# A change to a kernel

A Trainium2 kernel in raw Bass. Each change is traced through the code before it is run; then its result is given, and at the end why.

## The inputs

From the reference program:

~~~python
kernel_name = 'mk_gnn_resnorm_d4_gnn_r64_44fae6'
~~~

The reference program's inputs, by name, type and shape:

~~~text
x: float32 [50000, 128]
src: int32 [12500]
dst: int32 [12500]
edge_attr_128: float32 [12500, 128]
edge_attr_16: float32 [12500, 16]
L0_gnn_W1: float32 [256, 128]
L0_gnn_b1: float32 [256]
L0_gnn_W2: float32 [128, 256]
L0_gnn_b2: float32 [128]
L1_gnn_W1: float32 [128, 128]
L1_gnn_b1: float32 [128]
L1_gnn_W2: float32 [128, 128]
L1_gnn_b2: float32 [128]
L2_gnn_W: float32 [128, 128]
L2_gnn_att_src: float32 [128]
L2_gnn_att_dst: float32 [128]
L2_gnn_bias: float32 [128]
L2_gnn_gamma: float32 [128]
L2_gnn_beta: float32 [128]
L3_gnn_W_in_w: float32 [128, 128]
L3_gnn_W_in_b: float32 [128]
L3_gnn_W_upd_w: float32 [256, 128]
L3_gnn_W_upd_b: float32 [128]
L3_gnn_W_out_w: float32 [128, 128]
L3_gnn_W_out_b: float32 [128]
L3_gnn_ln1_g: float32 [128]
L3_gnn_ln1_b: float32 [128]
L3_gnn_ln2_g: float32 [128]
L3_gnn_ln2_b: float32 [128]
L3_gnn_ffn1_w: float32 [128, 512]
L3_gnn_ffn1_b: float32 [512]
L3_gnn_ffn2_w: float32 [512, 128]
L3_gnn_ffn2_b: float32 [128]
~~~

## The kernel

This version passes the check below. Parts that the changes do not touch are left out, as marked.

~~~python
from contextlib import ExitStack
import concourse.bass as bass
from concourse import mybir
F32 = mybir.dt.float32
BF16 = mybir.dt.bfloat16
I32 = mybir.dt.int32
ALU = mybir.AluOpType
ACT = mybir.ActivationFunctionType
P = 128
TILES = 4
GROUP = TILES * P
NODES = 50000
# ... lines 13 to 30 left out
        self.slot = offset % ring
# ... lines 32 to 37 left out
    def item(self, lag):
        it = Item(self.turn, self.offset - lag, self.ring)
        if isinstance(it.n, int) and not 0 <= it.n < self.count:
            return None
        return it
# ... lines 43 to 52 left out
def need(engine, sem, item, back=0):
    value = item.n + 1 - back
    if not isinstance(value, int) or value > 0:
        engine.wait_ge(sem, value)
def need_dma(engine, sems, item, back=0, dmas=1):
    value = (item.turn + 1 - back) * (16 * dmas)
    if not isinstance(value, int) or value > 0:
        engine.wait_ge(sems[item.slot], value)
# ... lines 61 to 101 left out
        self.ve, self.sem, self.base, self.n = ve, sem, base, 0
# ... lines 103 to 113 left out
        link(ve.scalar_tensor_tensor(out=y, in0=t, scalar=1.5, in1=y, op0=ALU.add, op1=ALU.mult))
NORM_LINKS = 8 + RSQRT_LINKS + 1
class Norms:
# ... lines 117 to 128 left out
    def take(self, ve, step, which, buf, chain):
        for j in range(TILES):
            last = ve.bn_stats(self.stats[step.offset % 2][:, which * TILES + j, :], tile(buf, j))
            if j < TILES - 1:
                next(chain, None)
        return last
    def chain(self, ve, step, measured):
        if isinstance(step.i, int) and step.i > self.last:
            return
        for sem, item in measured:
# ... lines 139 to 157 left out
        ve.scalar_tensor_tensor(out=v, in0=d, scalar=P / 4.0, in1=v, op0=ALU.mult, op1=ALU.add).then_inc(self.sem, 1)
# ... lines 159 to 183 left out
        ve.scalar_tensor_tensor(out=shift, in0=mean, scalar=-1.0, in1=rstd, op0=ALU.mult, op1=ALU.mult)\
# ... lines 185 to 206 left out
def edge_rows(table, item, first=NPAD):
    return table[bass.ds(item.n * GROUP + first, GROUP), :].rearrange("(j p) d -> p j d", p=P)
def as_tiles(buf):
    return buf[:, :].rearrange("p (j d) -> p j d", j=TILES)
def wide(buf, half):
    return buf[:, :, half * P:(half + 1) * P]
# ... lines 213 to 308 left out
def map_phase(nc, sh, dram):
    with ExitStack() as stack:
        s = Scope(nc, stack, "map")
        R = 4
# ... lines 313 to 315 left out
        with nc.Block() as block:
            @block.gpsimd
            def _(pool):
                def scatter(step):
                    it = step.item(0)
                    need_dma(pool, scattered, it, 1, TILES)
# ... lines 322 to 354 left out
def dense_front_phase(nc, sh, dram):
    with ExitStack() as stack:
        s = Scope(nc, stack, "fr")
        R = 4
# ... lines 359 to 365 left out
        norms = Norms(s, 2, GROUPS - 1 + NORM2)
        LOOK_KEEP = 2
        ends = (("src", sh.src_cols, sh.src_map), ("dst", sh.dst_cols, sh.dst_map))
# ... lines 369 to 380 left out
        with nc.Block() as block:
            @block.sync
            def _(sp):
                def step(st):
                    if it := st.item(0):
                        need(sp, q["x_T"], it, R)
                        need(sp, q["xb_done"], it, R)
                        sp.dma_start(as_tiles(xin[it.slot]), node_rows(dram.x, it)).then_inc(x_loaded[it.slot], 16)
                    if it := Step(st.turn, st.offset, R, ECOLS).item(LOOK_KEEP):
                        need_dma(sp, x_landed, it, 0, 2)
                        sp.dma_start(dram.x_ends[bass.ds(it.n * P, P), :].rearrange("p (k d) -> p k d", k=2),
                                     x_ends[it.slot][:, :, :]).then_inc(x_ends_stored[it.slot], 16)
                    if it := st.item(MM2):
                        need(sp, q["h2_out"], it)
                        sp.dma_start(node_rows(dram.h2, it), as_tiles(h2[it.slot])).then_inc(h2_stored[it.slot], 16)
                    if it := st.item(NORM1):
                        need(sp, q["x1_done"], it)
                        sp.dma_start(node_rows(dram.x1, it), as_tiles(x1[it.slot])).then_inc(x1_stored[it.slot], 16)
                    if it := st.item(MMH):
                        need(sp, q["x2_done"], it)
                        need(sp, q["h_out"], it)
                        sp.dma_start(node_rows(dram.x2h, it), x2h[it.slot][:, :, :]).then_inc(x2h_stored[it.slot], 16)
# ... lines 403 to 408 left out
            def _(pool):
                def step(st):
                    if it := st.item(MM1):
                        need_dma(pool, x_loaded, it)
# ... lines 413 to 421 left out
                    if it := tiles.item(LOOK_KEEP):
                        need_dma(pool, looked, it, 0, 2)
                        need_dma(pool, x_landed, it, 0, 2)
                        for e, _, kept in ends:
                            last = pool.tensor_copy(kept[:, bass.ds(it.n, 1), :],
                                                    looked_up[e][it.slot][:, :].rearrange("p (a t) -> p a t", a=1))
                        last.then_inc(look_kept, 1)
                    if it := tiles.item(0):
                        need(pool, look_kept, it, R)
                        need_dma(pool, x_ends_stored, it, 1)
# ... lines 432 to 445 left out
            def _(pe):
                def step(st):
# ... lines 448 to 462 left out
                    if it := st.item(T_X):
                        need_dma(pe, x_loaded, it)
# ... lines 465 to 481 left out
                    if it := st.item(T_X2):
# ... lines 483 to 486 left out
                        for j in range(TILES):
                            last = pe.transpose(tile(bT, j), wide(x2h[it.slot], 0)[:, j, :], sh.ident[:, :])
# ... lines 489 to 491 left out
            def _(act):
                def step(st):
# ... lines 494 to 499 left out
                    if it := st.item(MM2):
                        need(act, q["mm2"], it)
                        need_dma(act, h2_stored, it, 1)
# ... lines 503 to 517 left out
                    if it := st.item(MMH):
                        need(act, q["mmh"], it)
                        need(act, q["summed"], it, 2)
                        act.activation(wide(x2h[it.slot], 1), as_tiles(bH), ACT.Copy).then_inc(q["h_out"], 1)
# ... lines 522 to 526 left out
                    if it := st.item(NORM2):
                        norms.ready(act, st)
                        need_dma(act, x2h_stored, it, 1)
                        need(act, q["summed"], it, R)
                        for j in range(TILES):
                            _, rstd, shift = norms.columns(st, 1, j)
                            last = act.activation(wide(x2h[it.slot], 0)[:, j, :], tile(pre2[it.slot], j), ACT.Identity,
# ... lines 534 to 537 left out
            def _(ve):
                norms.prepare(ve)
                def step(st):
                    chain = norms.chain(ve, st, [(q["meas2"], st.item(MM4 + 1)), (q["meas1"], st.item(MM2 + 1))])
                    if it := st.item(SUM):
# ... lines 543 to 545 left out
                        for j in range(TILES):
                            alone = sh.alone[:, bass.ds(it.n * TILES + j, 1)]
                            ve.scalar_tensor_tensor(out=sh.sum1[:, j, :], in0=wide(x2h[it.slot], 1)[:, j, :],
                                                    scalar=alone, in1=sh.sum1[:, j, :], op0=ALU.mult, op1=ALU.add)
                            next(chain, None)
# ... lines 551 to 553 left out
                            if j < TILES - 1:
                                next(chain, None)
                        last.then_inc(q["summed"], 1)
                        next(chain, None)
                    if it := st.item(MM2):
# ... lines 559 to 563 left out
                        next(chain, None)
                        need(ve, q["pre1_done"], it)
                        norms.take(ve, st, 0, pre1[it.slot], chain).then_inc(q["meas1"], 1)
                    if it := st.item(MM4):
# ... lines 568 to 572 left out
                        next(chain, None)
                        need(ve, q["pre2_done"], it)
                        norms.take(ve, st, 1, pre2[it.slot], chain).then_inc(q["meas2"], 1)
                    for _ in chain:
                        pass
                    if it := st.item(NORM1):
                        norms.ready(ve, st)
                        need_dma(ve, x1_stored, it, 1)
# ... lines 581 to 591 left out
class Gathers:
# ... lines 593 to 598 left out
    def issue(self, pool, it):
        pool.tensor_copy(self.idx[it.slot][:, :], self.columns[:, bass.ds(it.n * TILES, TILES)])\
            .then_inc(self.copied, 1)
        need_apart(pool, self.started, self.copied, it)
        for j in range(TILES):
            pool.indirect_dma_start(self.rows[it.slot][:, j, :], None, self.table,
                                    bass.IndirectOffsetOnAxis(ap=self.idx[it.slot][:, j:j + 1], axis=0))\
                .then_inc(self.landed[it.slot], 16)
    def wait(self, engine, it, back=0):
        need_dma(engine, self.landed, it, back, TILES)
# ... lines 609 to 617 left out
def edge_gcn1_phase(nc, sh, dram):
    with ExitStack() as stack:
        s = Scope(nc, stack, "e1")
        R = 4
# ... lines 622 to 629 left out
        q = {n: s.sem(n) for n in ["scaled", "src_T", "summed", "sum_T", "v_done", "u_done", "u_T", "uT_out", "mm1",
                                   "relu1", "mm2", "h2_out", "xob_done"]}
        with nc.Block() as block:
            @block.sync
            def _(sp):
                def step(st):
                    if it := st.item(0):
                        need(sp, q["scaled"], it, R)
                        need(sp, q["v_done"], it, R)
                        need(sp, q["xob_done"], it, R)
                        sp.dma_start(ends[it.slot][:, :, :], edge_rows(dram.x_ends, it, 0))\
                          .then_inc(ends_loaded[it.slot], 16)
                    if it := st.item(SCALE):
                        need(sp, q["xob_done"], it)
                        sp.dma_start(edge_rows(dram.x_own, it, 0), as_tiles(xob[it.slot])).then_inc(xob_stored[it.slot], 16)
                    if it := st.item(MM2):
                        need(sp, q["h2_out"], it)
                        sp.dma_start(edge_rows(dram.h2, it), as_tiles(h2s[it.slot])).then_inc(h2_stored[it.slot], 16)
# ... lines 648 to 652 left out
            def _(pool):
                def step(st):
                    if it := st.item(SCALE):
                        need_dma(pool, ends_loaded, it)
                        need_dma(pool, xob_stored, it, 1)
                        pool.tensor_tensor(as_tiles(xob[it.slot]), wide(ends[it.slot], 1), as_tiles(sh.b2_4), ALU.add)\
                            .then_inc(q["xob_done"], 1)
                run_steps(pool, CHUNKS, LAGS, R, step)
            @block.vector
            def _(ve):
                def step(st):
                    if it := st.item(SCALE):
                        need_dma(ve, ends_loaded, it)
                        need(ve, q["src_T"], it, 2)
                        for j in range(TILES):
                            last = ve.tensor_scalar(tile(scaled[it.slot], j), wide(ends[it.slot], 0)[:, j, :],
                                                    column(sh.src_root, it, j), None, ALU.mult)
                        last.then_inc(q["scaled"], 1)
                    if it := st.item(T_SRC):
                        need(ve, q["src_T"], it)
                        need(ve, q["sum_T"], it, 2)
                        need(ve, q["summed"], it, 1)
                        segment_sum(ve, it, sums, sh.same[:, bass.ds(it.n * GROUP, GROUP)], bS[:, :])\
                            .then_inc(q["summed"], 1)
                    if it := st.item(T_SUM):
                        need(ve, q["sum_T"], it)
                        need(ve, q["u_done"], it, 2)
                        for j in range(TILES):
                            last = ve.scalar_tensor_tensor(out=tile(v[it.slot], j), in0=wide(ends[it.slot], 1)[:, j, :],
                                                           scalar=column(sh.dst_root, it, j), in1=tile(bA, j),
                                                           op0=ALU.mult, op1=ALU.add)
                        last.then_inc(q["v_done"], 1)
                run_steps(ve, CHUNKS, LAGS, R, step)
            @block.scalar
            def _(act):
                def step(st):
# ... lines 689 to 698 left out
                    if it := st.item(MM2):
                        act.wait_ge(sh.started, 1)
                        need(act, q["mm2"], it)
                        need_dma(act, h2_stored, it, 1)
# ... lines 703 to 706 left out
                    if it := st.item(T_SUM):
# ... lines 708 to 712 left out
                        last.then_inc(q["u_done"], 1)
                run_steps(act, CHUNKS, LAGS, R, step)
            @block.tensor
            def _(pe):
                def step(st):
                    if it := st.item(MM1):
                        need(pe, q["uT_out"], it)
                        need(pe, q["relu1"], it, 1)
                        pe.matmul(bMa[:, :], mat["L0_W1a"], uT[it.slot][:, :], start=True, stop=True)
                        pe.matmul(bMb[:, :], mat["L0_W1b"], uT[it.slot][:, :], start=True, stop=True)\
                          .then_inc(q["mm1"], 1)
                    if it := st.item(T_SRC):
                        need(pe, q["scaled"], it)
                        need(pe, q["summed"], it, 1)
                        transpose4(pe, bS, scaled[it.slot], sh.ident[:, :]).then_inc(q["src_T"], 1)
                    if it := st.item(T_SUM):
                        need(pe, q["summed"], it)
                        need(pe, q["v_done"], it, 1)
                        transpose4(pe, bA, sums[it.slot], sh.ident[:, :]).then_inc(q["sum_T"], 1)
                    if it := st.item(T_U):
                        need(pe, q["u_done"], it)
                        need(pe, q["uT_out"], it, 1)
                        transpose4(pe, bU, u[it.slot], sh.ident[:, :]).then_inc(q["u_T"], 1)
                    if it := st.item(MM2):
                        need(pe, q["relu1"], it)
                        need(pe, q["h2_out"], it, 1)
                        product_nm(pe, bH, [(r1a[it.slot], mat["L0_W2a"]), (r1b[it.slot], mat["L0_W2b"])])\
                            .then_inc(q["mm2"], 1)
                run_steps(pe, CHUNKS, LAGS, R, step)
def edge_gcn2_phase(nc, sh, dram):
    with ExitStack() as stack:
        s = Scope(nc, stack, "e2")
        R = 4
        T_SRC, T_SUM, NORM = 1, 2, 3
        LAGS = NORM
        src = Gathers(s, sh.started, "src", dram.h2, sh.src_row, P, R)
        xob, h2o, x1, pre = (s.ring(n, R) for n in ("xob", "h2o", "x1", "pre"))
        sums, w = (s.pair(n, R) for n in ("sums", "w"))
        norms = Norms(s, 1, CHUNKS - 1 + NORM)
# ... lines 752 to 754 left out
        with nc.Block() as block:
            @block.gpsimd
            def _(pool):
                def step(st):
                    if it := st.item(0):
                        need(pool, q["src_T"], it, R)
                        src.issue(pool, it)
                run_steps(pool, CHUNKS, LAGS, R, step)
            @block.sync
            def _(sp):
                def step(st):
                    if it := st.item(0):
                        need(sp, q["pre_done"], it, R)
                        sp.dma_start(as_tiles(xob[it.slot]), edge_rows(dram.x_own, it, 0)).then_inc(own_loaded[it.slot], 16)
                        sp.dma_start(as_tiles(h2o[it.slot]), edge_rows(dram.h2, it)).then_inc(own_loaded[it.slot], 16)
                    if it := st.item(NORM):
                        need(sp, q["x1_done"], it)
                        sp.dma_start(edge_rows(dram.x1, it), as_tiles(x1[it.slot])).then_inc(x1_stored[it.slot], 16)
# ... lines 773 to 776 left out
            def _(pe):
                def step(st):
                    if it := st.item(T_SUM):
                        need(pe, q["summed"], it)
                        need(pe, q["w_done"], it, 1)
                        transpose4(pe, bA, sums[it.slot], sh.ident[:, :]).then_inc(q["sum_T"], 1)
                    if it := st.item(T_SRC):
                        src.wait(pe, it)
                        need(pe, q["summed"], it, 1)
                        transpose4(pe, bS, flat(src.rows[it.slot]), sh.ident[:, :]).then_inc(q["src_T"], 1)
                run_steps(pe, CHUNKS, LAGS, R, step)
            @block.vector
            def _(ve):
                norms.prepare(ve)
                def step(st):
# ... lines 792 to 794 left out
                    next(chain, None)
                    if it := st.item(T_SUM):
                        need(ve, q["sum_T"], it)
                        need_dma(ve, own_loaded, it, 0, 2)
                        ve.tensor_tensor(w[it.slot][:, :], bA[:, :], h2o[it.slot][:, :], ALU.add)\
                          .then_inc(q["w_done"], 1)
                        next(chain, None)
                        need(ve, q["w_done"], it)
                        need(ve, q["x1_done"], it, R)
                        for j in range(TILES):
# ... lines 805 to 807 left out
                            if j < TILES - 1:
                                next(chain, None)
                        last.then_inc(q["pre_done"], 1)
                        next(chain, None)
                        need(ve, q["pre_done"], it)
                        norms.take(ve, st, 0, pre[it.slot], chain).then_inc(q["meas"], 1)
# ... lines 814 to 823 left out
            def _(act):
                def step(st):
                    if it := st.item(NORM):
                        norms.ready(act, st)
                        need_dma(act, x1_stored, it, 1)
                        norms.apply_scalar(act, st, 0, x1[it.slot], pre[it.slot]).then_inc(q["x1_done"], 1)
                run_steps(act, CHUNKS, LAGS, R, step)
def edge_gine_phase(nc, sh, dram):
    with ExitStack() as stack:
        s = Scope(nc, stack, "e3")
        R = 4
# ... lines 835 to 837 left out
        src = Gathers(s, sh.started, "src", dram.x1, sh.src_row, P, R)
# ... lines 839 to 842 left out
        norms = Norms(s, 1, CHUNKS - 1 + NORM)
        bS, bO, bE, bF, bT, bH = (s.bank(n) for n in ("S", "O", "E", "F", "T", "H"))
        loaded, stored = s.sems("ld", R), s.sems("st", R)
        q = {n: s.sem(n) for n in ["msg", "msg_relu", "src_T", "own_T", "x1b_done", "summed", "u_done", "mm3", "relu3",
                                   "mm4", "pre_done", "meas", "x2_done", "x2_T", "x2T_out", "mmh", "h_out"]}
        with nc.Block() as block:
            @block.gpsimd
            def _(pool):
                def step(st):
                    if it := st.item(0):
                        need(pool, q["msg"], it, R)
                        src.issue(pool, it)
                    if it := st.item(T_IN):
                        need_dma(pool, loaded, it, 0, 2)
                        need(pool, q["pre_done"], it, R)
                        pool.tensor_tensor(x1b[it.slot][:, :], x1o[it.slot][:, :], sh.l1b2_4[:, :], ALU.add)\
                            .then_inc(q["x1b_done"], 1)
                run_steps(pool, CHUNKS, LAGS, R, step)
            @block.sync
            def _(sp):
                def step(st):
                    if it := st.item(0):
                        need(sp, q["msg"], it, R)
                        need(sp, q["own_T"], it, R)
                        need(sp, q["x1b_done"], it, R)
                        sp.dma_start(as_tiles(ea[it.slot]), edge_rows(dram.edge_attr, it, 0)).then_inc(loaded[it.slot], 16)
                        sp.dma_start(as_tiles(x1o[it.slot]), edge_rows(dram.x1, it)).then_inc(loaded[it.slot], 16)
                    if it := st.item(MMH):
                        need(sp, q["x2_done"], it)
                        need(sp, q["h_out"], it)
                        sp.dma_start(edge_rows(dram.x2h, it), x2h[it.slot][:, :, :]).then_inc(stored[it.slot], 16)
# ... lines 874 to 877 left out
            def _(pe):
                def step(st):
                    if it := st.item(T_IN):
# ... lines 881 to 883 left out
                        need_dma(pe, loaded, it, 0, 2)
                        need(pe, q["u_done"], it, 1)
# ... lines 886 to 894 left out
                    if it := st.item(MM3):
                        need(pe, q["u_done"], it)
# ... lines 897 to 899 left out
                    if it := st.item(T_X2):
                        need(pe, q["x2_done"], it)
                        need(pe, q["x2T_out"], it, 1)
                        for j in range(TILES):
                            last = pe.transpose(tile(bT, j), wide(x2h[it.slot], 0)[:, j, :], sh.ident[:, :])
# ... lines 905 to 907 left out
            def _(ve):
                norms.prepare(ve)
                def step(st):
# ... lines 911 to 913 left out
                    next(chain, None)
                    if it := st.item(MSG):
                        src.wait(ve, it)
                        need_dma(ve, loaded, it, 0, 2)
                        need(ve, q["src_T"], it, 2)
                        ve.tensor_tensor(msg[it.slot][:, :], flat(src.rows[it.slot]), ea[it.slot][:, :], ALU.add)\
                          .then_inc(q["msg"], 1)
                        next(chain, None)
                    if it := st.item(T_IN):
                        need(ve, q["src_T"], it)
                        need(ve, q["summed"], it, 1)
                        need(ve, q["u_done"], it, 2)
                        segment_sum(ve, it, sums, sh.same[:, bass.ds(it.n * GROUP, GROUP)], bS[:, :])\
                            .then_inc(q["summed"], 1)
                        next(chain, None)
# ... lines 929 to 931 left out
                        ve.tensor_tensor(uT[it.slot][:, :], bO[:, :], sums[it.slot][:, :], ALU.add)\
                          .then_inc(q["u_done"], 1)
                        next(chain, None)
                    if it := st.item(MM4):
# ... lines 936 to 940 left out
                        next(chain, None)
                        need(ve, q["pre_done"], it)
                        norms.take(ve, st, 0, pre[it.slot], chain).then_inc(q["meas"], 1)
# ... lines 944 to 947 left out
            def _(act):
                def step(st):
                    if it := st.item(MSG):
                        need(act, q["msg"], it)
                        act.activation(msg[it.slot][:, :], msg[it.slot][:, :], ACT.Relu).then_inc(q["msg_relu"], 1)
                    if it := st.item(MMH):
                        need(act, q["mmh"], it)
                        act.activation(wide(x2h[it.slot], 1), as_tiles(bH), ACT.Copy).then_inc(q["h_out"], 1)
                    if it := st.item(MM3):
                        need(act, q["mm3"], it)
                        need(act, q["mm4"], it, 2)
                        act.activation(r3[it.slot][:, :], bE[:, :], ACT.Relu, bias=vcol["L1_b1"])\
                           .then_inc(q["relu3"], 1)
                    if it := st.item(T_X2):
                        need(act, q["x2_T"], it)
                        need(act, q["mmh"], it, 2)
                        act.activation(x2T[it.slot][:, :], bT[:, :], ACT.Copy).then_inc(q["x2T_out"], 1)
                    if it := st.item(NORM):
                        norms.ready(act, st)
                        need_dma(act, stored, it, 1)
                        for j in range(TILES):
                            _, rstd, shift = norms.columns(st, 0, j)
                            last = act.activation(wide(x2h[it.slot], 0)[:, j, :], tile(pre[it.slot], j), ACT.Identity,
                                                  bias=shift, scale=rstd)
                        last.then_inc(q["x2_done"], 1)
                run_steps(act, CHUNKS, LAGS, R, step)
def edge_gat_phase(nc, sh, dram):
    with ExitStack() as stack:
        s = Scope(nc, stack, "e4")
        R = 4
        T_IN, LOGIT, MAXIMUM, EXPONENT, SUMS, T_OUT, SUM = 1, 2, 3, 4, 5, 6, 7
        LAGS = SUM
        src = Gathers(s, sh.started, "src", dram.x2h, sh.src_row, 2 * P, 2)
# ... lines 981 to 986 left out
        bS, bD, bZ, bZs, bN, bL = (s.bank(n) for n in ("S", "D", "Z", "Zs", "N", "L"))
# ... lines 988 to 994 left out
        with nc.Block() as block:
            @block.gpsimd
            def _(pool):
                def step(st):
                    if it := st.item(SUMS):
                        need(pool, q["c_exp"], it)
                        pool.tensor_tensor(c[it.slot][:, :], c[it.slot][:, :], sh.same[:, bass.ds(it.n * GROUP, GROUP)],
                                           ALU.mult).then_inc(q["c_done"], 1)
                        need(pool, q["ws_exp"], it)
                        need(pool, q["num_T"], it, 2)
                        pool.tensor_tensor(num[it.slot][:, :], es[it.slot][:, :], hdT[it.slot][:, :], ALU.mult)\
                            .then_inc(q["num1"], 1)
                    if it := st.item(0):
                        need(pool, q["src_T"], it, 2)
                        src.issue(pool, rows_item(it))
                        need(pool, q["dst_T"], it, 2)
                        dst.issue(pool, rows_item(it))
                run_steps(pool, CHUNKS, LAGS, R, step)
            @block.tensor
            def _(pe):
                def step(st):
# ... lines 1016 to 1031 left out
                    if it := st.item(T_IN):
                        here = rows_item(it)
                        src.wait(pe, here)
                        need(pe, q["hsT_out"], it, 1)
                        for j in range(TILES):
                            last = pe.transpose(tile(bS, j), wide(src.rows[here.slot], 1)[:, j, :], sh.ident[:, :])
# ... lines 1038 to 1040 left out
                        for j in range(TILES):
                            last = pe.transpose(tile(bD, j), wide(dst.rows[here.slot], 1)[:, j, :], sh.ident[:, :])
# ... lines 1043 to 1082 left out
            def _(ve):
                def step(st):
# ... lines 1085 to 1113 left out
                    if it := st.item(T_OUT):
                        need(ve, q["den_T"], it)
                        need(ve, q["o_out"], it, R)
                        ve.reciprocal(rden[it.slot][:, :], as_tiles(bL)[:, :, 0]).then_inc(q["rden_done"], 1)
# ... lines 1118 to 1156 left out
def batch_norm_phase(nc, sh, dram):
    with ExitStack() as stack:
# ... lines 1159 to 1163 left out
        with nc.Block() as block:
# ... lines 1165 to 1178 left out
            def _(ve):
# ... lines 1180 to 1195 left out
                for j in range(TILES):
                    link(ve.tensor_copy(tile(sh.bn_scale_4, j), y[:, :]))
                    link(ve.tensor_copy(tile(sh.bn_shift_4, j), row[:, :]))
def back_phase(nc, sh, dram, edges):
    with ExitStack() as stack:
        s = Scope(nc, stack, "be" if edges else "bk")
        R = 4
        count = CHUNKS if edges else GROUPS
        LOAD = 1 if edges else 0
        Z, X3P, NORM0, T_X3 = LOAD + 1, LOAD + 2, LOAD + 3, LOAD + 4
        S3P, NORM_S, T_S3, MMS, MD = 2, 3, 4, 5, 6
        Y = MD + 1 if edges else T_X3 + 1
        NORM1, T_N1, FFN1, FFN2, NORM2, X4P, NORM3 = (Y + k for k in range(1, 8))
        KEEP = X4P - R
        LAGS = NORM3 + 1 if edges else NORM3
        mat, vcol = sh.mat, sh.vcol
        xh = s.ring("xh", R, (P, TILES, 2 * P))
        x3k, x3l = s.ring("x3k", R), s.ring("x3l", R)
        depth = R if edges else 2
        x3T, x3p, tT = (s.ring(n, depth) * (R // depth) for n in ("x3T", "x3p", "tT"))
        x3, x4, z, t1p, n1, t2p, n2, x4p = (s.pair(n, R) for n in (
            "x3", "x4", "z", "t1p", "n1", "t2p", "n2", "x4p"))
        g = [s.pair(f"g{k}", R) for k in range(4)]
        norms = Norms(s, 5 if edges else 4, count - 1 + NORM3)
        bT, bY, bN, bO = (s.bank(n) for n in ("T", "Y", "N", "O"))
        bG = [s.bank(f"G{k}") for k in range(2 if edges else 4)]
        xh_loaded, out_stored = s.sems("xhld", R), s.sems("outst", R)
        names = ["z1", "z2", "x3p_done", "meas0", "x3_done", "x3_T", "x3T_out", "x3k_done", "kept", "mmy",
                 "t1p_done", "meas1", "n1_done", "n1_T", "tT_out", "tb1", "tb2", "mmg", "gelu", "mmo", "t2p_done",
                 "meas2", "n2_done", "u_done", "x4p_done", "meas3", "x4_done"]
        if edges:
            names += ["sz1", "sz2", "s3p_done", "meas4", "s3_done", "s3_T", "s3T_out", "mms", "mmh", "hmax",
                      "hmax_b", "h_out", "md_done", "big_done", "rep_copied"]
            src = Gathers(s, sh.started, "src", dram.x2h, sh.src_row, 2 * P, R)
# ... lines 1230 to 1233 left out
            sz, hT, big = s.sb("sz", [P, GROUP]), s.sb("hT", [P, GROUP]), s.sb("big", [P, GROUP])
            bS, bH = s.bank("S"), s.bank("H")
        else:
            tb = s.ring("tb", R)
        q = {n: s.sem(n) for n in names}
        with nc.Block() as block:
            @block.sync
            def _(sp):
                def step(st):
                    if it := st.item(LOAD):
                        need(sp, q["x3p_done"], it, R)
                        rows = edge_rows(dram.x2h, it) if edges else node_rows(dram.x2h, it)
                        sp.dma_start(xh[it.slot][:, :, :], rows).then_inc(xh_loaded[it.slot], 16)
                    if not edges and (it := st.item(NORM3)):
                        need(sp, q["x4_done"], it)
                        sp.dma_start(node_rows(dram.out, it), as_tiles(x4[it.slot])).then_inc(out_stored[it.slot], 16)
                run_steps(sp, count, LAGS, R, step)
                for k in range(R):
                    if not edges:
# ... lines 1253 to 1263 stand in the diff
                            .then_inc(q["rep_copied"], 1)
                        need_apart(pool, sh.started, q["rep_copied"], it)
                        need(pool, q["x4_done"], it)
                        for j in range(TILES):
# ... lines 1268 to 1297 stand in the diff
                        pool.wait_ge(scattered[k], 16 * TILES * len(range(k, count, R)))
            @block.tensor
            def _(pe):
                def step(st):
                    if it := st.item(FFN2):
                        gelus = it.n * 4 + 4
                        pe.wait_ge(q["gelu"], gelus)
                        need(pe, q["t2p_done"], it, 1)
                        pairs = [(g[k][it.slot], mat["F2" + "abcd"[k]]) for k in range(4)]
                        if edges:
                            pairs.append((tT[it.slot], sh.ident[:, :]))
                        product_nm(pe, bO, pairs).then_inc(q["mmo"], 1)
                    if edges and (it := st.item(MMS)):
                        need(pe, q["s3T_out"], it)
                        need(pe, q["hmax"], it, 1)
                        pe.matmul(bS[:, :], mat["W_in"], s3T[it.slot][:, :], start=True, stop=True)\
                          .then_inc(q["mms"], 1)
                    if edges and (it := st.item(MD)):
                        need(pe, q["x3T_out"], it)
# ... lines 1317 to 1319 left out
                    if it := st.item(T_X3):
                        need(pe, q["x3_done"], it)
                        need(pe, q["x3T_out"], it, 1)
                        if edges and (other := st.item(T_S3 + 1)):
                            need(pe, q["s3T_out"], other)
                        transpose4(pe, bT, x3[it.slot], sh.ident[:, :]).then_inc(q["x3_T"], 1)
                    if it := st.item(T_N1):
                        need(pe, q["n1_done"], it)
                        need(pe, q["tT_out"], it, 1)
                        transpose4(pe, bN, n1[it.slot], sh.ident[:, :]).then_inc(q["n1_T"], 1)
# ... lines 1330 to 1337 left out
                    if it := st.item(Y):
# ... lines 1339 to 1341 left out
                        if edges:
                            need(pe, q["md_done"], it)
                            pairs.append((md[it.slot], sh.fold_bot[:, :]))
                        product_nm(pe, bY, pairs).then_inc(q["mmy"], 1)
                    if edges and (it := st.item(T_S3)):
                        need(pe, q["s3_done"], it)
                        need(pe, q["s3T_out"], it, 1)
                        if other := st.item(T_X3):
# ... lines 1350 to 1353 left out
            def _(act):
                def step(st):
                    if edges and (it := st.item(MD)):
# ... lines 1357 to 1363 left out
                    if it := st.item(T_X3):
# ... lines 1365 to 1367 left out
                    if it := st.item(T_N1):
                        need(act, q["n1_T"], it)
                        if edges:
# ... lines 1371 to 1383 left out
                    if edges and (it := st.item(NORM0)):
                        norms.ready(act, st)
                        need(act, q["x3_T"], it, 2)
                        need(act, q["x3k_done"], it, 2)
                        norms.apply_scalar(act, st, 0, x3[it.slot], x3p[it.slot]).then_inc(q["x3_done"], 1)
                    if edges and (it := st.item(NORM_S)):
# ... lines 1390 to 1392 left out
                    if it := st.item(NORM1):
                        norms.ready(act, st)
                        need(act, q["n1_T"], it, 2)
                        if not edges:
                            need(act, q["tb1"], it, 2)
                        norms.apply_scalar(act, st, 1, n1[it.slot], t1p[it.slot]).then_inc(q["n1_done"], 1)
                    if it := st.item(NORM2):
                        norms.ready(act, st)
                        need(act, q["x4p_done"], it, 2)
                        norms.apply_scalar(act, st, 2, n2[it.slot], t2p[it.slot]).then_inc(q["n2_done"], 1)
                    if it := st.item(NORM3):
                        norms.ready(act, st)
                        if before := st.item(NORM3 + 2):
                            if edges:
                                need_dma(act, scattered, before, 0, TILES)
                            else:
                                need_dma(act, out_stored, before)
                        norms.apply_scalar(act, st, 3, x4[it.slot], x4p[it.slot]).then_inc(q["x4_done"], 1)
                    if edges and (it := st.item(T_S3)):
                        need(act, q["s3_T"], it)
                        need(act, q["mms"], it, 2)
                        act.activation(s3T[it.slot][:, :], bT[:, :], ACT.Copy).then_inc(q["s3T_out"], 1)
                run_steps(act, count, LAGS, R, step)
# ... lines 1416 to 1426 stand in the diff
                        uses += [("s3_done", NORM_S), ("x3_done", NORM0)]
                    for name, lag in uses:
                        if before := st.item(lag + 2):
                            need(ve, q[name], before)
                            break
                    next(chain, None)
                    if it := st.item(X3P):
                        need(ve, q["z2"], it)
                        need_dma(ve, xh_loaded, it)
                        need(ve, q["x3_done"], it, depth)
                        ve.scalar_tensor_tensor(out=as_tiles(x3p[it.slot]), in0=as_tiles(z[it.slot]), scalar=0.0,
                                                in1=wide(xh[it.slot], 0), op0=ALU.max, op1=ALU.add)\
                          .then_inc(q["x3p_done"], 1)
                        next(chain, None)
# ... lines 1441 to 1461 stand in the diff
                        need(ve, q["s3p_done"], it, 1)
                        ve.tensor_tensor(as_tiles(sz), wide(rows, 1), as_tiles(sh.bn_scale_4), ALU.mult)\
                          .then_inc(q["sz1"], 1)
                        next(chain, None)
                        need(ve, q["sz1"], it)
                        ve.tensor_tensor(sz[:, :], sz[:, :], sh.bn_shift_4[:, :], ALU.add).then_inc(q["sz2"], 1)
                        next(chain, None)
                        need(ve, q["sz2"], it)
                        need(ve, q["s3_done"], it, R)
                        ve.scalar_tensor_tensor(out=as_tiles(s3p[it.slot]), in0=as_tiles(sz), scalar=0.0,
                                                in1=wide(rows, 0), op0=ALU.max, op1=ALU.add)\
                          .then_inc(q["s3p_done"], 1)
                        next(chain, None)
                        need(ve, q["s3p_done"], it)
                        norms.take(ve, st, 4, s3p[it.slot], chain).then_inc(q["meas4"], 1)
                    if it := st.item(FFN2):
                        need(ve, q["mmo"], it)
                        need(ve, q["n2_done"], it, 2)
                        if not edges:
                            need(ve, q["tb2"], it)
                        ve.tensor_tensor(t2p[it.slot][:, :], bO[:, :],
                                         sh.f2_b_4[:, :] if edges else tb[it.slot][:, :], ALU.add)\
                          .then_inc(q["t2p_done"], 1)
# ... lines 1485 to 1490 stand in the diff
                        ve.tensor_scalar(big[:, :], same, 0.5, 2.0 * BIG, ALU.subtract, ALU.mult)\
                          .then_inc(q["big_done"], 1)
                        next(chain, None)
                        need(ve, q["big_done"], it)
                        need(ve, q["mms"], it)
                        need(ve, q["hmax_b"], it, 2)
                        start = -BIG
                        if not (isinstance(it.n, int) and it.n == 0):
                            start = hmax[it.slot - 1][:, GROUP - 1:GROUP]
                        ve.tensor_tensor_scan(hmax[it.slot][:, :], big[:, :], bS[:, :], start, ALU.min,
                                              ALU.max).then_inc(q["hmax"], 1)
                    for _ in chain:
                        pass
                    if not edges and (it := st.item(NORM0)):
                        norms.ready(ve, st)
                        need(ve, q["x3_T"], it, 2)
                        need(ve, q["x3k_done"], it, 2)
                        norms.apply_vector(ve, st, 0, x3[it.slot], x3p[it.slot]).then_inc(q["x3_done"], 1)
                    if edges and (it := st.item(MD)):
# ... lines 1510 to 1513 left out
                    if it := st.item(Y):
                        need(ve, q["mmy"], it)
                        need(ve, q["n1_done"], it, 2)
# ... lines 1517 to 1519 left out
                        norms.take(ve, st, 1, t1p[it.slot], chain).then_inc(q["meas1"], 1)
                run_steps(ve, count, LAGS, R, step)
def repeat_rows_phase(nc, sh):
    with ExitStack() as stack:
        s = Scope(nc, stack, "rep")
        copied = s.sem("copied")
        with nc.Block() as block:
            @block.vector
            def _(ve):
                link = Link(ve, copied, 0)
                for out, row in ((sh.b2_4, sh.vrow["L0_b2"]), (sh.l1b2_4, sh.vrow["L1_b2"]),
                                 (sh.ln1_g_4, sh.vrow["ln1_g"]), (sh.ln1_b_f2_4, sh.ln1_b_f2[:, :]),
                                 (sh.f2_b_4, sh.vrow["f2_b"]),
                                 (sh.ln2_g_4, sh.vrow["ln2_g"]), (sh.ln2_b_4, sh.vrow["ln2_b"]),
# ... lines 1534 to 1543 left out
def graph_layers(nc, x, src_cols, dst_cols, next_cols, dst_row, edge_attr, mats, vcols, vrows, out):
    dram, sh = Tables(), Shared()
# ... lines 1546 to 1555 left out
    with ExitStack() as stack:
        s = Scope(nc, stack, "sh")
        sh.mats = s.sb("mats", [P, len(MATS) * P])
        sh.vcols = s.sb("vcols", [P, len(VECS)])
        sh.mat = {n: sh.mats[:, k * P:(k + 1) * P] for k, n in enumerate(MATS)}
        sh.vcol = {n: sh.vcols[:, k:k + 1] for k, n in enumerate(VECS)}
        sh.ident = s.sb("ident", [P, P])
        sh.started = s.sem("started")
        sh.same = s.sb("same", [P, EPAD], BF16)
        sh.src_cols, sh.dst_cols, sh.rep_rows, sh.src_row, sh.dst_row = (
            s.sb(n, [P, ECOLS], I32) for n in ("src_cols", "dst_cols", "rep_rows", "src_row", "dst_row"))
        sh.is_rep, sh.src_root, sh.dst_root = (s.sb(n, [P, ECOLS]) for n in ("is_rep", "src_root", "dst_root"))
        sh.fold_self, sh.fold_bot = s.sb("fold_self", [P, P]), s.sb("fold_bot", [P, P])
        (sh.ln1_g_4, sh.ln1_b_f2_4, sh.ln2_g_4, sh.ln2_b_4, sh.fold_bias_4, sh.bn_scale_4,
         sh.bn_shift_4, sh.f2_b_4) = (s.sb(n, [P, GROUP]) for n in (
            "ln1_g_4", "ln1_b_f2_4", "ln2_g_4", "ln2_b_4", "fold_bias_4", "bn_scale_4", "bn_shift_4",
# ... lines 1572 to 1602 left out
def kernel(x, src, dst, edge_attr_128, edge_attr_16, **w):
# ... lines 1604 to 1611 left out
    src, dst, x = np.asarray(src), padded(np.asarray(dst), NODES), np.asarray(x)
# ... lines 1613 to 1625 left out
    arrays = {
        "x": x_pad, "src_cols": columns(padded(src, 0)), "dst_cols": columns(dst),
# ... lines 1628 to 1639 left out
~~~

## The check

Each version is built for the chip and then run in the instruction-level simulator with its race detector on. The run must end, and the outputs must be finite and agree with the reference within bounds. A version can fail by a data race, a semaphore race, a deadlock, NaN or inf, wrong values, a read of memory that it has not written, or a refusal by the build. The simulator fills memory that was never written with NaN and refuses most reads of bytes that still belong to an earlier tile. The race detector takes semaphore waits and drains, with what follows from them, as order. Queue order serves between TensorE's matmuls and transposes, except in the row-tile case below; on another engine it does not order a compute instruction's write after an earlier compute instruction's read, whatever the distance. It also counts as data races, when nothing orders them, two engines on one PSUM bank and 32-partition quadrant, reads included; two matmuls from different row tiles of one tiling mode into one bank and quadrant; and two Pool instructions in which different Q7 cores both read or both write the same 16 partitions, the cores being counted from each operand's start partition. A wait on an engine's compute instruction covers its earlier compute instructions. Most reads of SBUF or PSUM bytes last written under another tensor's name are refused, padding included.

## Change 1, to the kernel above

~~~diff
--- before.py
+++ after.py
@@ -1253,11 +1253,39 @@
                         sp.wait_ge(out_stored[k], 16 * len(range(k, count, R)))
             @block.gpsimd
             def _(pool):
-                def step(st):
-                    if it := st.item(X4P):
-                        need(pool, q["n2_done"], it)
-                        pool.tensor_tensor(n2[it.slot][:, :], n2[it.slot][:, :], sh.ln2_g_4[:, :], ALU.mult)\
-                            .then_inc(q["u_done"], 1)
+                def gain(it):
+                    need(pool, q["n2_done"], it)
+                    pool.tensor_tensor(n2[it.slot][:, :], n2[it.slot][:, :], sh.ln2_g_4[:, :], ALU.mult)\
+                        .then_inc(q["u_done"], 1)
+                def step(st):
+                    if not edges and (it := st.item(X4P)):
+                        gain(it)
+                    if it := st.item(Z):
+                        need_dma(pool, xh_loaded, it)
+                        need(pool, q["x3p_done"], it, 2)
+                        pool.tensor_tensor(as_tiles(z[it.slot]), wide(xh[it.slot], 1), as_tiles(sh.bn_scale_4), ALU.mult)\
+                            .then_inc(q["z1"], 1)
+                        need(pool, q["z1"], it)
+                        pool.tensor_tensor(z[it.slot][:, :], z[it.slot][:, :], sh.bn_shift_4[:, :], ALU.add)\
+                            .then_inc(q["z2"], 1)
+                    if edges and (it := st.item(0)):
+                        need(pool, q["s3p_done"], it, R)
+                        src.issue(pool, it)
+                    if it := st.item(T_X3):
+                        need(pool, q["x3_done"], it)
+                        need(pool, q["kept"], it, R)
+                        pool.tensor_tensor(x3k[it.slot][:, :], x3[it.slot][:, :], sh.ln2_b_4[:, :], ALU.add)\
+                            .then_inc(q["x3k_done"], 1)
+                    if not edges and (it := st.item(T_N1)):
+                        need(pool, q["n1_done"], it)
+                        need(pool, q["t2p_done"], it, R)
+                        pool.tensor_tensor(tb[it.slot][:, :], n1[it.slot][:, :], sh.ln1_g_4[:, :], ALU.mult)\
+                            .then_inc(q["tb1"], 1)
+                        need(pool, q["tb1"], it)
+                        pool.tensor_tensor(tb[it.slot][:, :], tb[it.slot][:, :], sh.ln1_b_f2_4[:, :], ALU.add)\
+                            .then_inc(q["tb2"], 1)
+                    if edges and (it := st.item(X4P)):
+                        gain(it)
                     if edges and (it := st.item(LAGS)):
                         need_dma(pool, scattered, it, 1, TILES)
                         pool.tensor_copy(rep_idx[it.slot][:, :], sh.rep_rows[:, bass.ds(it.n * TILES, TILES)])\
@@ -1268,30 +1296,6 @@
                             pool.indirect_dma_start(dram.out, bass.IndirectOffsetOnAxis(ap=rep_idx[it.slot][:, j:j + 1], axis=0),
                                                     tile(x4[it.slot], j), None, bounds_check=NPAD - 1,
                                                     oob_is_err=False).then_inc(scattered[it.slot], 16)
-                    if edges and (it := st.item(0)):
-                        need(pool, q["s3p_done"], it, R)
-                        src.issue(pool, it)
-                    if it := st.item(T_X3):
-                        need(pool, q["x3_done"], it)
-                        need(pool, q["kept"], it, R)
-                        pool.tensor_tensor(x3k[it.slot][:, :], x3[it.slot][:, :], sh.ln2_b_4[:, :], ALU.add)\
-                            .then_inc(q["x3k_done"], 1)
-                    if it := st.item(Z):
-                        need_dma(pool, xh_loaded, it)
-                        need(pool, q["x3p_done"], it, 2)
-                        pool.tensor_tensor(as_tiles(z[it.slot]), wide(xh[it.slot], 1), as_tiles(sh.bn_scale_4), ALU.mult)\
-                            .then_inc(q["z1"], 1)
-                        need(pool, q["z1"], it)
-                        pool.tensor_tensor(z[it.slot][:, :], z[it.slot][:, :], sh.bn_shift_4[:, :], ALU.add)\
-                            .then_inc(q["z2"], 1)
-                    if not edges and (it := st.item(T_N1)):
-                        need(pool, q["n1_done"], it)
-                        need(pool, q["t2p_done"], it, R)
-                        pool.tensor_tensor(tb[it.slot][:, :], n1[it.slot][:, :], sh.ln1_g_4[:, :], ALU.mult)\
-                            .then_inc(q["tb1"], 1)
-                        need(pool, q["tb1"], it)
-                        pool.tensor_tensor(tb[it.slot][:, :], tb[it.slot][:, :], sh.ln1_b_f2_4[:, :], ALU.add)\
-                            .then_inc(q["tb2"], 1)
                 run_steps(pool, count, LAGS, R, step)
                 if edges:
                     for k in range(R):
@@ -1416,11 +1420,29 @@
             @block.vector
             def _(ve):
                 norms.prepare(ve)
+                def residual(st, it, chain):
+                    need(ve, q["u_done"], it)
+                    need(ve, q["kept"], it)
+                    need(ve, q["x4_done"], it, 2)
+                    ve.tensor_tensor(x4p[it.slot][:, :], n2[it.slot][:, :], x3l[it.slot][:, :], ALU.add)\
+                      .then_inc(q["x4p_done"], 1)
+                    next(chain, None)
+                    need(ve, q["x4p_done"], it)
+                    norms.take(ve, st, 3, x4p[it.slot], chain).then_inc(q["meas3"], 1)
+                    next(chain, None)
+                def keep(it, chain):
+                    need(ve, q["x3k_done"], it)
+                    need(ve, q["x4p_done"], it, R)
+                    ve.tensor_copy(x3l[it.slot][:, :], x3k[it.slot][:, :]).then_inc(q["kept"], 1)
+                    next(chain, None)
                 def step(st):
                     measured = [(q["meas1"], st.item(Y + 1)), (q["meas2"], st.item(FFN2 + 1))]
                     if edges:
-                        measured.append((q["meas4"], st.item(S3P + 1)))
-                    measured += [(q["meas3"], st.item(X4P + 1)), (q["meas0"], st.item(X3P + 1))]
+                        measured = [measured[0], (q["meas3"], st.item(X4P + 1)), measured[1],
+                                    (q["meas4"], st.item(S3P + 1))]
+                    else:
+                        measured.append((q["meas3"], st.item(X4P + 1)))
+                    measured.append((q["meas0"], st.item(X3P + 1)))
                     chain = norms.chain(ve, st, measured)
                     uses = [("x4_done", NORM3), ("n2_done", NORM2), ("n1_done", NORM1)]
                     if edges:
@@ -1441,21 +1463,11 @@
                         need(ve, q["x3p_done"], it)
                         norms.take(ve, st, 0, x3p[it.slot], chain).then_inc(q["meas0"], 1)
                         next(chain, None)
-                    if it := st.item(X4P):
-                        need(ve, q["u_done"], it)
-                        need(ve, q["kept"], it)
-                        need(ve, q["x4_done"], it, 2)
-                        ve.tensor_tensor(x4p[it.slot][:, :], n2[it.slot][:, :], x3l[it.slot][:, :], ALU.add)\
-                          .then_inc(q["x4p_done"], 1)
-                        next(chain, None)
-                        need(ve, q["x4p_done"], it)
-                        norms.take(ve, st, 3, x4p[it.slot], chain).then_inc(q["meas3"], 1)
-                        next(chain, None)
-                    if it := st.item(KEEP):
-                        need(ve, q["x3k_done"], it)
-                        need(ve, q["x4p_done"], it, R)
-                        ve.tensor_copy(x3l[it.slot][:, :], x3k[it.slot][:, :]).then_inc(q["kept"], 1)
-                        next(chain, None)
+                    if not edges:
+                        if it := st.item(X4P):
+                            residual(st, it, chain)
+                        if it := st.item(KEEP):
+                            keep(it, chain)
                     if edges and (it := st.item(S3P)):
                         src.wait(ve, it)
                         rows = src.rows[it.slot]
@@ -1485,6 +1497,11 @@
                         next(chain, None)
                         need(ve, q["t2p_done"], it)
                         norms.take(ve, st, 2, t2p[it.slot], chain).then_inc(q["meas2"], 1)
+                    if edges:
+                        if it := st.item(X4P):
+                            residual(st, it, chain)
+                        if it := st.item(KEEP):
+                            keep(it, chain)
                     if edges and (it := st.item(MMS)):
                         same = sh.same[:, bass.ds(it.n * GROUP, GROUP)]
                         need(ve, q["hmax"], it, 1)
~~~

### Trace

1. The hunks, in order.
- Pool, hunk 1: the `X4P` multiply becomes `gain(it)` (buffer `n2`, waits `n2_done`, increments `u_done`). With `edges` false it stays first. With `edges` true it moves behind `Z`, the gather issue, and `T_X3`. `Z` (`xh`, `z`, `z1`, `z2`), `item(0)`, `T_X3` (`x3k`, `x3k_done`, `kept`) and `T_N1` (`tb`) now stand ahead of the scatter.
- Pool, hunk 2: the old copies of these blocks, behind the scatter, go.
- Vector, hunk 3: `residual` (`x4p`, `meas3`) and `keep` (`x3l`, `kept`) become functions. For edges the `measured` order becomes meas1, meas3, meas2, meas4, meas0.
- Vector, hunk 4: `residual` and `keep` run at the old place only for `not edges`.
- Vector, hunk 5: with `edges` they run after `FFN2` and before `MMS`.
No buffer, bank, shape or semaphore is added.

2. Lags. For edges: LOAD=1, Z=2, X3P=3, NORM0=4, T_X3=5; S3P=2 is implied by `S3P, NORM_S, T_S3, MMS, MD = 2, 3, 4, 5, 6`; Y=MD+1=7. Then NORM1=8, T_N1=9, FFN1=10, FFN2=11, NORM2=12, X4P=13, NORM3=14, KEEP=13-4=9, LAGS=15. For nodes: LOAD=0, Z=1, X3P=2, NORM0=3, T_X3=4, Y=5, NORM1=6, T_N1=7, FFN1=8, FFN2=9, NORM2=10, X4P=11, NORM3=12, KEEP=7. At step t a lag L gives item t-L, since `Item(self.turn, self.offset - lag, self.ring)` subtracts the lag.

3. Moving `Z` forward on Pool. Does it lose an order? `z` is a pair: slot reuse is held by `need(pool, q["x3p_done"], it, 2)`, for item t-4 at step t in edges. Vector makes x3p of item t-4 at step t-1 (lag 3). The second Pool op waits on `z1` itself. Reads of `xh` wait on `xh_loaded`. Every wait travels with its block. Closed by those `need` lines.

4. Gather on Pool at step t: item t, `need(pool, q["s3p_done"], it, R)` asks for item t-4, made by Vector at step t-2 (lag 2). No same-step dependence. Closed.

5. `T_X3` on Pool, nodes. Item t-4 with `need(pool, q["kept"], it, R)` asks for item t-8. `KEEP` has lag 7, so item t-8 was kept at step t-1. Also `gain` is still first. Vector at step t-1 needs `u_done` of item t-12, from Pool's step t-1. No cycle. Closed for nodes.

6. `T_X3` on Pool, edges. Item t-5, and `need(pool, q["kept"], it, R)` has value n+1-4 = t-8, so items up to t-9 must be kept. `KEEP` has lag 9, so item t-9 is kept by Vector in the same step t. Does anything ahead of `keep` on Vector wait for something behind `T_X3` on Pool?

7. Vector, edges, at step t runs `residual` (item t-13) and then `keep` (item t-9). `residual` begins with `need(ve, q["u_done"], it)`, value t-12. `u_done` is incremented only by `gain`, and `gain` for item t-13 stands in Pool's step t, after the `T_X3` block: `if edges and (it := st.item(X4P)): gain(it)`.

8. Numbers by hand.
- Step 5: Pool T_X3 item 0, kept value 1-4 = -3, no wait.
- Step 8: item 3, value 0, no wait.
- Step 9: item 4, value 1; Vector keeps item 0 at step 9, and item(13) is -4, so no `residual` stands in front. `keep` needs x3k item 0, made at step 5. It passes.
- Step 12: item 7, value 4; Vector keeps item 3, still no `residual`.
- Step 13: Pool T_X3 item 8, value 9-4 = 5. `kept` is 4 after step 12. Vector at step 13 first enters `residual` for item 0 and waits `u_done` >= 1. Pool's `gain` for item 0 is behind its wait on `kept` >= 5. Vector's `keep` for item 4 is behind its wait on `u_done` >= 1.
Both queues run in order, and the Trainium skill's page "Trainium Architecture — The Big Picture" says each engine has its own instruction stream, synchronized only through semaphores. Neither wait can be met.

9. Could the cycle be broken elsewhere? Another increment of `u_done` or `kept` would do it; the printed Pool and Vector code has one of each. Could the old code have had the same cycle? There `gain` was first on Pool, so at step 13 `u_done` became 1 before the wait on `kept`, Vector passed `residual`, then `keep` gave 5. The reorder is what removes this. A count below 9 chunks would also avoid it, because item 8 must exist. The definition of `CHUNKS` is left out; the phase is driven by ring turns with non-integer item numbers handled in `need`, so the count is far more than two turns of four.

10. Remaining Vector changes. `FFN2` (item t-11) waits `mmo`, `n2_done` back 2: item t-13, ScalarE's lag 12, step t-1. No new trouble. `S3P` now stands before `residual`: waits for the gather landing for item t-2, issued two steps earlier. Closed.

11. The chain order. `measured` holds waits on Vector's own `meas*` semaphores, each with lag one more than its take, so every one was incremented in the previous step. Permuting them alters no entry's own count; which of the entries `chain` waits for depends on its left-out lines. Likely closed.

12. Scatter after `gain`: item t-15 waits `x4_done`, made by ScalarE at step t-1 (lag 14). ScalarE's NORM3 waits `need_dma(act, scattered, before, 0, TILES)` for item t-16, scattered at Pool's step t-1. No cycle comes from here.

13. Weighing. Likely no race or stale read follows from the moved blocks, as each holds its own waits for the buffers traced above. The one fault is the cycle in the edge variant: Pool `T_X3` waits `kept`, Vector `keep` is behind `residual`, `residual` waits `u_done`, and `gain` is behind `T_X3`. It is met at step 13 on every schedule. The forecast is a deadlock.

Verdict before the run: it deadlocks (chance of passing: 3 in 100).

### Result

The version deadlocked.

~~~text
DeadlockException: Deadlock detected!
simulate(): machine quiescent with 7 timeline(s) still parked — deadlock:
  Core 0: DVE waits for PL, PL waits for DVE.
  The program has branches, so an instruction said to be still to come may never run.
  Core 0: DVE is stuck at I-26069 (EventSemaphore, just before kernel.py:1427): be_u_done (Sem143) is 0 and must be >= 1. PL I-21314 (TensorTensor, kernel.py:1258) would add 1, but comes 1 instruction after I-21312, where PL is stuck; 24 more instructions would add to it.
  Core 0: PL is stuck at I-21312 (TensorTensor, kernel.py:1277): be_kept (Sem128) is 4 and must be >= 5. DVE I-26080 (TensorCopy, kernel.py:1436) would add 1, but comes 8 instructions after I-26069, where DVE is stuck; 20 more instructions would add to it.
  Core 0: SP is stuck at I-20984 (DMACopy, kernel.py:1246): be_x3p_done (Sem122) is 11 and must be >= 12. DVE I-26105 (TensorScalarPtr, kernel.py:1459) would add 1, but comes 23 instructions after I-26069, where DVE is stuck; 13 more instructions would add to it.
  Core 0: PE is stuck at I-22492 (EventSemaphore, just before kernel.py:1317): be_s3T_out (Sem153) is 9 and must be >= 10. ACT I-24099 (Activation, kernel.py:1418) would add 1, but comes 20 instructions after I-24075, where ACT is stuck; 15 more instructions would add to it.
  Core 0: ACT is stuck at I-24075 (EventSemaphore, just before kernel.py:201): be_norm_link (Sem101) is 279 and must be >= 280. DVE I-26072 (TensorScalarPtr, kernel.py:184) would add 1, but comes 2 instructions after I-26069, where DVE is stuck; 500 more instructions would add to it.
~~~

## Trying a fix

Steps 7 and 8 found this cycle: DVE needs `be_u_done` >= 1 and has 0, while PL needs `be_kept` >= 5 and has 4. A repair must put `gain` before Pool's `T_X3`; swapping `keep` and `residual` fails, because `keep` waits `x4p_done` for the reused `x3l` slot.

~~~diff
--- before.py
+++ after.py
@@ -1272,4 +1272,6 @@
                         need(pool, q["s3p_done"], it, R)
                         src.issue(pool, it)
+                    if edges and (it := st.item(X4P)):
+                        gain(it)
                     if it := st.item(T_X3):
                         need(pool, q["x3_done"], it)
@@ -1285,6 +1287,4 @@
                         pool.tensor_tensor(tb[it.slot][:, :], tb[it.slot][:, :], sh.ln1_b_f2_4[:, :], ALU.add)\
                             .then_inc(q["tb2"], 1)
-                    if edges and (it := st.item(X4P)):
-                        gain(it)
                     if edges and (it := st.item(LAGS)):
                         need_dma(pool, scattered, it, 1, TILES)
~~~

At step 13 `gain` of item 0 now waits only for `n2_done`, made by ScalarE at step 12, so `residual` and then `keep` run and `be_kept` reaches 5. `Z` and the gather stay ahead of `gain`; their waits reach back to earlier Vector steps. Vector's new order stays. The remaining risk is a race hidden behind the deadlock, perhaps in the left-out chain code, though the `measured` order still runs from the latest take back. Chance of passing: 88 in 100.

The patched version passed the check.

The run confirms that `gain` ahead of `T_X3` ends the deadlock, and the check found no second fault behind it; the patched version was not run on a chip. The patch cures the fault. It gives up part of the change: for edges `x3k` again stands behind the wait on `n2_done`, while `Z` and the gather stay ahead. "A repair must put `gain` before" is too strict: among other things it takes for granted that `x3k` and `x3l` keep `R` slots. A deeper `x3k` would move the wait on `kept` back, and a deeper `x3l` would let `keep` stand before `residual`.

## Why change 1 failed

The rule comes from the code and is confirmed by the message: a wait cannot be met when its increment stands behind a wait on another in-order queue that is itself held by the first. Before the change, `gain` at the head of Pool's step protected these lines.

A chip would hang too (not run): the Trainium skill's "Debugging Trainium Hangs" names unsatisfiable semaphore waits as a cause.

The trace in hindsight. The forecast was right, and by the real cause. Steps 6 to 8 decided it, and they hold. Step 9 inferred from the ring turns and the non-integer item numbers that there are far more than 8 chunks, which the printed lines do not prove, since the definition of `CHUNKS` is left out; the stall on `kept` settles that item 8 is reached, which is all the cycle needs. Step 11 rested in part on left-out lines of `chain`; the patched version keeps the new `measured` order and passed, so that doubt is closed for this check.

To carry over. When blocks are reordered on one in-order engine, list for each moved block the waits it now stands behind, and check whether any engine on the way to satisfying them, directly or through others, must first pass a wait on the moved block's increment, running by hand to the first step at which both the waiting blocks are active.
